# A change to a kernel

A Trainium2 kernel in raw Bass. Each change is traced through the code before it is run; then its result is given, and at the end why.

## The inputs

The reference program's inputs, by name, type and shape:

~~~text
L0_attn_x: float32 [4, 512, 512]
L0_attn_w_qkv: float32 [1536, 512]
L0_attn_w_proj: float32 [512, 512]
L0_attn_theta: float32 [16, 1, 32]
L0_ffn_w_gate: int8 [512, 2048]
L0_ffn_w_up: int8 [512, 2048]
L0_ffn_w_down: int8 [2048, 512]
L0_ffn_s_gate: float32 [2048]
L0_ffn_s_up: float32 [2048]
L0_ffn_s_down: float32 [512]
L1_attn_Wq: float32 [512, 512]
L1_attn_bq: float32 [512]
L1_attn_Wk: float32 [512, 512]
L1_attn_bk: float32 [512]
L1_attn_Wv: float32 [512, 512]
L1_attn_bv: float32 [512]
L1_attn_Wg: float32 [512, 512]
L1_attn_bg: float32 [512]
L1_ffn_gate_weight: float32 [32, 512]
L1_ffn_gate_up_proj: float32 [32, 384, 512]
L1_ffn_down_proj: float32 [32, 512, 192]
L1_ffn_similarity: float32 [32, 32]
~~~

## The kernel

This version passes the check below. Parts that the changes do not touch are left out, as marked.

~~~python
from contextlib import ExitStack, contextmanager
import concourse.bass as bass
from concourse import mybir
from concourse.alu_op_type import AluOpType as ALU
import numpy as np
F32 = mybir.dt.float32
F16 = mybir.dt.float16
I8 = mybir.dt.int8
I16 = mybir.dt.int16
I32 = mybir.dt.int32
U32 = mybir.dt.uint32
ACT = mybir.ActivationFunctionType
# ... lines 13 to 15 left out
KD = DIM // P
BATCH, SEQ = 4, 512
TOK = BATCH * SEQ
NT = TOK // P
# ... lines 20 to 23 left out
EXPERTS, TOPK, PRIM, DFF = 32, 8, 4, 192
WS = 16.0
FS = 64.0
EPS = 1e-5
NBLK = TOK * TOPK // P + EXPERTS - 1
NSLOT = 8
NG = 8
# ... lines 31 to 34 left out
XROW = DIM + EXPERTS
ROWS = TOK + P
# ... lines 37 to 61 left out
def build(nc, ins, out):
    ctx = ExitStack()
    with ctx:
# ... lines 65 to 69 left out
        XT = sb("XT", [P, 2, KD, TOK], F16)
# ... lines 71 to 143 left out
        kC, qC, gC, kvC, cumC, a1C, onesC = (r.take([SEQ], F32) for _ in range(7))
# ... lines 145 to 148 left out
        biasC = small[:, 84:100]
        kb16, vb16 = small[:, 100:104], small[:, 104:108]
        Wslot = Region(ARENA).take([NSLOT * 2 * WCOLS], F16)
        ROWS_B = TB * TOPK
        r = Region(ARENA)
        oneR = [[r.take([P], F16) for _ in range(ROWS_B)]] * 2
        oneV = [[r.take([4 * P], F16) for _ in range(ROWS_B)]] * 2
# ... lines 156 to 175 left out
        blkidx = r.take([NBLK], I32)
# ... lines 177 to 184 left out
        before = [r.take([TB, EXPERTS], F16) for _ in range(BATCH + 1)]
# ... lines 186 to 192 left out
        xg = [r.take([XROW], I32) for _ in range(NG)]
# ... lines 194 to 201 left out
        xrows = nc.dram_tensor("x_rows", (ROWS, XROW), I32, kind="Internal").ap()
        acc = [nc.dram_tensor(f"acc{i}", (ROWS, DIM), F32, kind="Internal").ap() for i in range(2)]
        bank = [ctx.enter_context(nc.psum_tensor(f"bank{i}", [P, 512], F32)) for i in range(8)]
# ... lines 205 to 221 left out
        kc_ready, vc_ready, qc_ready, gc_ready, kc_sb, qc_sb, gc_sb, kvc, a1_ready, a_ready, at_ready = (sem(n) for n in (
            "kc_ready", "vc_ready", "qc_ready", "gc_ready", "kc_sb", "qc_sb", "gc_sb", "kvc", "a1_ready", "a_ready", "at_ready"))
# ... lines 224 to 236 left out
        w_in, xg_in, y_out = sem("w_in"), [sem(f"xg_in{i}") for i in range(NG)], [sem(f"y_out{i}") for i in range(2)]
# ... lines 238 to 244 left out
        def w_piece(k):
            return ins["wqkv"][:, k, :], WS, 1536, Wqkv[:, 0, k, :], Wqkv[:, 1, k, :]
        pieces = [xt_piece(0, 0), w_piece(0), w_piece(1), xt_piece(0, 1), w_piece(2), w_piece(3)]
        for k in range(KD):
            pieces.append((ins["wproj"][:, k, :], WS, 512, Wproj[:, 0, k, :], Wproj[:, 1, k, :]))
        pieces += [xt_piece(b, kk) for b in range(1, BATCH) for kk in range(2)]
# ... lines 251 to 283 left out
        def load_words(engine, k, lo, hi):
            at = k.key[0] * 2 + lo
            _, words = nc.values_load_multi_w_load_instructions(packs[0:1, bass.ds(at, hi - lo)], (engine,), min_val=0, max_val=(1 << 31) - 1)
# ... lines 287 to 297 left out
        def _(sp):
# ... lines 299 to 344 left out
            def prep_load(n, s):
                e = ins["w_exp"][bass.ds(n, 1)].rearrange("a p n -> (a p) n")
                sp.dma_start(prepraw[s % 4], e[:, (s % 2) * HALF:(s % 2 + 1) * HALF]).then_inc(wp_raw[s % 4], 16)
            def prep_store(n, s):
                e = wsp[bass.ds(n, 1)].rearrange("a p j n -> (a p) j n")
                sp.dma_start(e[:, :, (s % 2) * HALF:(s % 2 + 1) * HALF], prepout[:, s % 2]).then_inc(wp_out[s % 2], 16)
            sp.dma_start(biasC, ins["bias_c"]).then_inc(c_small, 16)
# ... lines 352 to 370 left out
            with sp.Fori(1, BATCH - 1) as g:
# ... lines 372 to 375 left out
            for m in range(NM):
                sp.wait_ge(wp_lo, (BATCH - 1) * NM + m + 1)
                prep_store((BATCH - 1) * 8 + m // 2, m)
                if m + 4 < NM:
                    prep_load((BATCH - 1) * 8 + (m + 4) // 2, m + 4)
# ... lines 381 to 386 left out
            sp.wait_ge(gate_ready, BATCH * NM)
# ... lines 388 to 397 left out
            sp.dma_start(xrows[TOK:ROWS, 0:DIM], zeros.bitcast(I32)).then_inc(acc_init, 16)
            sp.dma_start(xrows[TOK:ROWS, DIM:XROW], zeros[:, 0:EXPERTS].bitcast(I32)).then_inc(acc_init, 16)
            sp.dma_start(acc[0][TOK:ROWS, :], zeros).then_inc(acc_init, 16)
            for t in range(ROWS // P):
                sp.dma_start(acc[1][t * P:(t + 1) * P, :], zeros).then_inc(acc_init, 16)
            cwcols = xrows[0:TOK, DIM:XROW].rearrange("(t p) n -> p t n", p=P)
            def store_rows(b):
                for tt in range(TB):
                    t = b * TB + tt
                    sp.wait_ge(x_lo, 2 * NT + t + 1)
                    sp.dma_start(xrows[t * P:(t + 1) * P, 0:DIM], hl4[tt].rearrange("p a n -> p (a n)").bitcast(I32)).then_inc(xr_out[tt], 16)
# ... lines 409 to 412 left out
            for b in range(BATCH - 2):
# ... lines 414 to 422 left out
            sp.wait_ge(logit_ready, BATCH)
            for tt in range(TB):
                sp.wait_ge(xr_out[tt], 16 * BATCH)
# ... lines 426 to 459 left out
        def _(pe):
# ... lines 461 to 467 left out
            def proj(t, j, dst, done):
                tk = bass.ds(t * P, P)
# ... lines 470 to 576 left out
            def ffn(g, first):
                for m in range(NM):
# ... lines 579 to 581 left out
                    tk = bass.ds(g * SEQ, SEQ)
# ... lines 583 to 617 left out
            with pe.Fori(1, BATCH) as g:
                ffn(g, False)
            order = ((1, kc_ready, 0), (2, vc_ready, 1), (0, qc_ready, 2), (3, gc_ready, 5))
            def gate_proj(s, n):
                j, done, b = order[n]
                g, et = s // KD, s % KD
                tk = bass.ds(g * SEQ, SEQ)
# ... lines 625 to 630 left out
                if n == 3:
                    pe.wait_ge(gc_sb, s)
# ... lines 633 to 651 left out
                pe.wait_ge(xt_new, 2 * NT + (b + 1) * TB)
                for tt in range(TB):
                    t = b * TB + tt
                    mm = three(bank[6][:, tt * EXPERTS:(tt + 1) * EXPERTS], lambda a, k: XT[:, a, k, t * P:(t + 1) * P],
                               lambda c, k: gwH[:, c, k, :])
                mm.then_inc(logit_ready, 1)
            def second_choices(b):
                pe.wait_ge(oh_ready, b + 1)
                for tt in range(TB):
                    mm = pe.transpose(bank[6][:, tt * P:(tt + 1) * P], oneh[:, tt, PRIM:TOPK, :].rearrange("p r e -> p (r e)"), ident32[:, :])
                mm.then_inc(ohT_ready, 1)
            def similarities(b):
                pe.wait_ge(bd_ready, 1)
                pe.wait_ge(ohT_sb, b + 1)
                for tt in range(TB):
                    mm = pe.matmul(bank[6][:, tt * P:(tt + 1) * P], ohT[:, tt, :], bdsim[:, :], start=True, stop=True)
                mm.then_inc(simrow_ready, 1)
            def ranks(b):
                pe.wait_ge(d_const, 16 * 14)
                pe.wait_ge(mask_ready, b + 1)
                d, m = rank_bank(b), mask.rearrange("p t e -> p (t e)")
                pe.matmul(d, tri[:, :], m, start=True, stop=False)
                for j in range(1, TB):
                    pe.matmul(d[:, j * EXPERTS:], ones[:, :], m[:, 0:(TB - j) * EXPERTS], start=False, stop=False)
                pe.matmul(d, ones[:, :], before[b].rearrange("p t e -> p (t e)"), start=False, stop=True).then_inc(rank_ready, 1)
            def slot_sums(b, lo=0, hi=TB * TOPK):
                for i in range(lo, hi):
                    n = b * ROWS_B + i
                    pe.wait_ge(onehot_ready, n + 1)
                    pe.wait_ge(row_pool if i % 2 == 0 else row_act, n // 2 + 1)
                    width = 4 * P if n == 0 else (b + 1) * P
                    one = i % len(oneR[b])
                    pe.matmul(bank[7][:, 0:width], oneR[b][one], oneV[b][one][:, 0:width],
                              start=n == 0, stop=n == BATCH * ROWS_B - 1).then_inc(onehot_used, 1)
            pe.wait_ge(wc_lo, len(wc_pieces))
            pe.wait_ge(silu_ready, BATCH * NM)
            pe.wait_ge(f_ready, BATCH * NM)
            for s in range(BATCH * KD):
                q, et = s // KD, s % KD
                if et == 0:
                    pe.wait_ge(xt_new, NT + (q + 1) * TB)
                gate_proj(s, 0)
                if et == 1 and q >= 2:
                    ranks(q - 2)
                if et == 2:
                    norm_transposes(q, 1)
                gate_proj(s, 1)
                if et == 2:
                    norm_transposes(q, 2)
                if et == 3 and q >= 1:
                    second_choices(q - 1)
                gate_proj(s, 2)
                if s > 0:
                    back(s - 1)
                if et == 2:
                    norm_transposes(q, 3)
                if et == 3 and q >= 1:
                    similarities(q - 1)
                gate_proj(s, 3)
                if et == 1:
                    norm_transposes(q, 0)
                if et == 2 and q >= 1:
                    logits(q - 1)
                if et == 3 and q >= 2:
                    slot_sums(q - 2)
            back(BATCH * KD - 1)
            for tt in range(TB):
                norm_transposes(BATCH, tt)
            ranks(2)
            logits(3)
            second_choices(3)
            similarities(3)
            slot_sums(2, 0, 12)
            ranks(3)
            pe.matmul(bank[1][0:EXPERTS, 0:1], before[BATCH][:, 0, :], ones[:, 0:1], start=True, stop=True).then_inc(cnt_ready, 1)
            pe.wait_ge(nb_ready, 1)
            pe.matmul(bank[2][0:EXPERTS, 0:1], upper[0:EXPERTS, :], nb[0:EXPERTS, 0:1], start=True, stop=True)
            pe.matmul(bank[3][0:1, 0:EXPERTS], nb[0:EXPERTS, 0:1], upper[0:EXPERTS, :], start=True, stop=True).then_inc(end_ready, 1)
            slot_sums(2, 12, ROWS_B)
            pe.wait_ge(ended_ready, 1)
            pe.matmul(bank[4][0:1, 0:NBLK], ones[0:EXPERTS, 0:1], ended[0:EXPERTS, 0:NBLK], start=True, stop=True)
            pe.matmul(bank[5][:, 0:NBLK], short[0:EXPERTS, :], ended[0:EXPERTS, 0:NBLK], start=True, stop=True).then_inc(rows_ready, 1)
            slot_sums(3)
            pe.wait_ge(slots_ready, 1)
            for c in range(4):
                mm = pe.transpose(bank[6][:, :].bitcast(F16)[:, c * P:(c + 1) * P], slots[:, c * P:(c + 1) * P], ident16[:, :])
            mm.then_inc(slotsT_ready, 1)
            pe.wait_ge(slotsT_sb, 1)
            for c in range(4):
                mm = pe.matmul(bank[5][:, 0:NBLK], slotsT[:, c, :], pick[:, c, 0:NBLK], start=c == 0, stop=c == 3)
            mm.then_inc(blk_ready, 1)
            def gather_transposes(k):
                pe.wait_ge(xg_in[k.u % NG], k.use(NG) * 16 + 16)
                if not k.before(2):
                    pe.wait_ge(xt_sb, k.i - 1)
                d = bank[k.u % 2][:, :].bitcast(F16)
                for c in range(2 * KD):
                    mm = pe.transpose(d[:, c * P:(c + 1) * P], xg[k.u % NG].bitcast(F16)[:, c * P:(c + 1) * P], ident16[:, :])
                mm.then_inc(xt_ready, 1)
            def weights(sl, j, c0, n):
                return Wslot[:, bass.ds(sl * (2 * WCOLS) + (j * WCOLS + c0), n)]
            def gate_up(k, sl, some):
                d = bank[2 + k.u % 2][:, 0:2 * DFF]
                for a, b, kd in some:
                    mm = pe.matmul(d, xTb[k.u % 2][:, a * KD + kd, :], weights(sl, b, kd * 2 * DFF, 2 * DFF),
# ... lines 757 to 807 left out
        def _(dve):
            own = Steps(dve, v_step)
            def split_lo(src, scale, hi, lo):
                return dve.scalar_tensor_tensor(lo, src, scale, hi, ALU.mult, ALU.subtract)
# ... lines 812 to 821 left out
            def tile(t):
                return X[:, bass.ds(t, 1), :].rearrange("p a n -> p (a n)")
            def split_piece(n):
                dve.wait_ge(w_hi, n + 1)
                src, scale, width, hi, lo = pieces[n]
                split_lo(slot(n), scale, hi, lo).then_inc(w_split, 1)
# ... lines 828 to 852 left out
            def rotate(t, j):
# ... lines 854 to 859 left out
                c = bass.ds(t % TB, 1)
                if isinstance(t, int) and t < TB:
                    dve.wait_ge(cos_done, t + 1)
                for n, tab in enumerate((cosT, sinT)):
                    i = dve.scalar_tensor_tensor(dst[:, :, n * HD:(n + 1) * HD], heads(bank[j][:, :]), 1 / WS,
# ... lines 865 to 879 left out
            def residual_a(t):
                dve.wait_ge(y_ready, t + 1)
                dve.scalar_tensor_tensor(resA, bank[4][:, :], 1 / WS, tile(t), ALU.mult, ALU.add).then_inc(r_ready, 1)
# ... lines 883 to 887 left out
            def attention(t, first, last):
# ... lines 889 to 896 left out
                kp = keep[:, bass.ds(t, 1)]
# ... lines 898 to 933 left out
            dve.wait_ge(x_in, 16 * BATCH)
# ... lines 935 to 947 left out
            def ffn(g, first):
                n0 = g * TB + (NT - TB)
                for m in range(NM):
# ... lines 951 to 961 left out
                    split_lo(prepraw[m % 4], WS, prepout[:, m % 2, 0, :], prepout[:, m % 2, 1, :]).then_inc(wp_lo, 1)
                    if first and m % 2 == 0:
                        dve.wait_ge(wc_hi, m // 2 + 1)
                        dve.wait_ge(d_conv, min(m // 2 + 1, 4))
                        split_lo(wcraw, WS, wc_pieces[m // 2][1], wc_pieces[m // 2][2]).then_inc(wc_lo, 1)
# ... lines 967 to 979 left out
            with own.loop(1, BATCH, 2 * TB) as g:
# ... lines 981 to 983 left out
            own.did(dve.tensor_scalar(kb16, biasC[:, KD:2 * KD], 1 / WS, None, ALU.mult))
            own.did(dve.tensor_scalar(vb16, biasC[:, 2 * KD:3 * KD], WS, None, ALU.mult))
# ... lines 986 to 990 left out
            def running_sum(s):
                et = s % KD
                dve.wait_ge(vc_ready, s + 1)
                dve.wait_ge(kc_sb, s + 1)
                if s > 0:
                    dve.wait_ge(cum_ready, s)
                dve.scalar_tensor_tensor(kvC, bank[1][:, :], vb16[:, et:et + 1], kC, ALU.add, ALU.mult).then_inc(kvc, 1)
                dve.wait_ge(kvc, s + 1)
                dve.wait_ge(a_ready, s)
                dve.tensor_tensor_scan(cumC, onesC, kvC, 0.0, ALU.mult, ALU.add).then_inc(cum_ready, 1)
            def residual(s):
                g, cols = s // KD, slice(s % KD * P, (s % KD + 1) * P)
                dve.wait_ge(at_ready, s + 1)
                if s % KD == 0:
                    dve.wait_ge(x_new, 2 * NT - TB + (g + 1) * TB)
                dve.tensor_tensor(resC[:, :, cols], bank[4][:, :].rearrange("p (t n) -> p t n", t=TB),
                                  X[:, g * TB:(g + 1) * TB, cols], ALU.add).then_inc(res_added, 1)
            def norms(q):
                if q == 0:
                    dve.wait_ge(r_ready, 2 * NT)
                else:
                    dve.wait_ge(res_added, q * KD)
                for tt in range(TB):
                    ln_stats(resC[:, tt, :], tt)
            B3 = [P, TB, EXPERTS]
            def choices(b):
# ... lines 1017 to 1031 left out
                dve.tensor_tensor(oneh.rearrange("p t r e -> p (t r) e"), iota.unsqueeze(1).to_broadcast([P, ROWS_B, EXPERTS]),
                                  idxf.rearrange("p t r -> p (t r)").unsqueeze(2).to_broadcast([P, ROWS_B, EXPERTS]),
# ... lines 1034 to 1038 left out
            def candidates(b):
                dve.wait_ge(oh_ready, b + 1)
                dve.wait_ge(simrow_sb, b + 1)
                for j in range(PRIM):
                    pr = prod[:, :, 0:PRIM, :]
                    step(dve.tensor_tensor(pr, simrow, oneh[:, :, j:j + 1, :].to_broadcast([P, TB, PRIM, EXPERTS]), ALU.mult))
                    step(dve.tensor_reduce(cand[:, :, :, j], pr, AX, ALU.add))
            def combine(b):
                step(dve.tensor_reduce(best, cand, AX, ALU.max))
                step(dve.tensor_tensor(ind, cand, best.unsqueeze(3).to_broadcast([P, TB, PRIM, PRIM]), ALU.is_equal))
                step(dve.tensor_scalar(rem, ind[:, :, :, 0], -1.0, 1.0, ALU.mult, ALU.add))
                for j in range(1, PRIM):
                    step(dve.tensor_tensor(ind[:, :, :, j], ind[:, :, :, j], rem, ALU.mult))
                    if j < PRIM - 1:
                        step(dve.tensor_tensor(rem, rem, ind[:, :, :, j], ALU.subtract))
                step(dve.tensor_scalar(best, best, 0.5, None, ALU.is_lt))
                step(dve.tensor_tensor(coef[:, :, PRIM:TOPK], top8[:, :, PRIM:TOPK], best, ALU.mult))
                step(dve.tensor_tensor(wmv, top8[:, :, PRIM:TOPK], coef[:, :, PRIM:TOPK], ALU.subtract))
                step(dve.tensor_tensor(ind, ind, wmv.unsqueeze(3).to_broadcast([P, TB, PRIM, PRIM]), ALU.mult))
                step(dve.tensor_reduce(wtmp, ind.rearrange("p t s q -> p t q s"), AX, ALU.add))
                step(dve.tensor_tensor(coef[:, :, 0:PRIM], top8[:, :, 0:PRIM], wtmp, ALU.add))
                step(dve.tensor_tensor(prod.rearrange("p t r e -> p (t r) e"), oneh.rearrange("p t r e -> p (t r) e"),
                                       coef.rearrange("p t r -> p (t r)").unsqueeze(2).to_broadcast([P, ROWS_B, EXPERTS]), ALU.mult))
                if b >= 2:
                    dve.wait_ge(cw_out[b % 2], 16 * (b // 2))
                dve.tensor_reduce(comb[b % 2], prod.rearrange("p t r e -> p t e r"), AX, ALU.add).then_inc(comb_ready, 1)
                dve.wait_ge(comb_ready, b + 1)
                if b == 0:
                    own.did(dve.memset(before[0], 0.0))
                step(dve.tensor_scalar(mask, comb[b % 2], 0.0, None, ALU.is_gt))
                step(dve.tensor_reduce(msum, mask.rearrange("p t e -> p e t"), AX, ALU.add))
                dve.tensor_tensor(before[b + 1], before[b], msum.unsqueeze(1).to_broadcast(B3), ALU.add).then_inc(mask_ready, 1)
            def places(b):
                dve.wait_ge(mask_ready, b + 1)
                dve.wait_ge(rank_ready, b + 1)
                if b > 0:
                    dve.wait_ge(onehot_used, b * ROWS_B)
                rank = rank_bank(b).rearrange("p (t e) -> p t e", t=TB).unsqueeze(2)
                step(dve.tensor_tensor(prod, oneh, rank.to_broadcast([P, TB, TOPK, EXPERTS]), ALU.mult))
                step(dve.tensor_reduce(rk, prod, AX, ALU.add))
                step(dve.tensor_scalar(rhi, rk, -63.5, 1 / P, ALU.add, ALU.mult))
                step(dve.tensor_scalar(rhi, rhi, MAGIC, MAGIC, ALU.add, ALU.subtract))
                own.did(dve.scalar_tensor_tensor(rlo, rhi, -float(P), rk, ALU.mult, ALU.add))
                step(dve.scalar_tensor_tensor(vcol, rhi, float(EXPERTS), idxf, ALU.mult, ALU.add))
                own.did(dve.tensor_scalar(rneg, rlo, -1.0, -1.0, ALU.mult, ALU.add))
                step(dve.tensor_scalar(rlo, rlo, 1.0, None, ALU.add))
                dve.memset(idle[:, :], 0.0).then_inc(list_ready, 1)
                step(dve.tensor_scalar(coef, coef, 0.0, None, ALU.is_gt))
                step(dve.scalar_tensor_tensor(vcol, vcol, 1.0, coef, ALU.add, ALU.mult))
            def one_hots(b, lo=0, hi=TB * TOPK):
                for i in range(lo, hi):
                    t, j = i // TOPK, i % TOPK
                    n, ring = b * ROWS_B + i, len(oneV[b])
                    if i >= ring:
                        dve.wait_ge(onehot_used, n - ring + 1)
                    width = 4 * P if n == 0 else (b + 1) * P
                    dve.tensor_scalar(oneV[b][i % ring][:, 0:width], iota512[:, 0:width], vcol[:, t, j:j + 1],
                                      pay[:, b * TB + t:b * TB + t + 1], ALU.is_equal, ALU.mult).then_inc(onehot_ready, 1)
            for s in range(BATCH * KD):
                q, et = s // KD, s % KD
                if et == 1 and q >= 2:
                    if q == 2:
                        dve.wait_ge(d_const, 16 * 14)
                    places(q - 2)
                if et == 2 and q >= 2:
                    one_hots(q - 2, ROWS_B // 2, ROWS_B)
                running_sum(s)
                if s > 0:
                    residual(s - 1)
                if et == 0:
                    norms(q)
                if s == 1:
                    dve.wait_ge(r_small, 16 * 2)
                    dve.wait_ge(w_hi, NPA + 1)
                    split_lo(gwraw.rearrange("p k n -> p (k n)"), WS, gwH[:, 0].rearrange("p k n -> p (k n)"),
                             gwH[:, 1].rearrange("p k n -> p (k n)")).then_inc(r_small, 1)
                if et == 1 and q >= 2:
                    one_hots(q - 2, 0, ROWS_B // 2)
                if et == 2 and q >= 1:
                    choices(q - 1)
                if et == 3 and q >= 1:
                    candidates(q - 1)
                    if q < BATCH - 1:
                        combine(q - 1)
            residual(BATCH * KD - 1)
            norms(BATCH)
            combine(2)
            places(2)
            choices(3)
            one_hots(2, 0, 12)
            candidates(3)
            combine(3)
            one = slice(0, EXPERTS)
            dve.wait_ge(cnt_ready, 1)
            step(dve.tensor_scalar(cnt[one, :], bank[1][one, 0:1], 1.0, 63.5, ALU.max, ALU.add))
            step(dve.tensor_scalar(cnt[one, :], cnt[one, :], 1 / P, MAGIC, ALU.mult, ALU.add))
            step(dve.tensor_scalar(nb[one, 0:1], cnt[one, :], MAGIC, None, ALU.subtract))
            dve.tensor_scalar(short[one, :], nb[one, 0:1].to_broadcast([EXPERTS, P]), -float(EXPERTS), base[one, :],
                              ALU.mult, ALU.add).then_inc(nb_ready, 1)
            one_hots(2, 12, ROWS_B)
            places(3)
            dve.wait_ge(end_ready, 1)
            step(dve.tensor_copy(endc[one, :], bank[2][one, 0:1]))
            dve.tensor_scalar(ended[one, 0:NBLK], iotab[one, :], endc[one, :], None, ALU.is_ge).then_inc(ended_ready, 1)
            own.did(dve.tensor_scalar(ends[0:1, :], bank[3][0:1, 0:EXPERTS], 1.0, None, ALU.add))
            one_hots(3, 0, 8)
            dve.wait_ge(rows_ready, 1)
            eflat = eblk.rearrange("p g j -> p (g j)")
            own.did(dve.memset(eflat[0:1, NBLK:], 0.0))
            own.did(dve.memset(packs[0:1, 0:1], 0))
            step(dve.tensor_scalar(eflat[0:1, 0:NBLK], bank[4][0:1, 0:NBLK], float(EXPERTS - 1), None, ALU.min))
            halves = packs.bitcast(I16).rearrange("p (g h) -> p g h", h=4)
            threes = eblk[0:1, :, 0:6].rearrange("p g (h j) -> p g h j", j=3)
            own.did(dve.scalar_tensor_tensor(last2[0:1, :], eblk[0:1, :, 7], 32.0, eblk[0:1, :, 6], ALU.mult, ALU.add))
            step(dve.scalar_tensor_tensor(pairs[0:1], threes[:, :, :, 2], 32.0, threes[:, :, :, 1], ALU.mult, ALU.add))
            own.did(dve.scalar_tensor_tensor(halves[0:1, :, 1:3], pairs[0:1], 32.0, threes[:, :, :, 0], ALU.mult, ALU.add))
            own.did(dve.tensor_copy(halves[0:1, :, 3], last2[0:1, :]))
            own.did(dve.scalar_tensor_tensor(halves[0:1, 1:20, 0], last2[0:1, 0:19], 32.0, eblk[0:1, 0:19, 5], ALU.mult, ALU.add))
            for c in range(4):
                own.did(dve.scalar_tensor_tensor(pick[:, c, 0:NBLK], bank[5][:, 0:NBLK], colneg[:, c:c + 1], blkneg[:, 0:NBLK],
                                                 ALU.add, ALU.is_equal))
            own.settle()
            dve.memset(idle[:, :], 0.0).then_inc(blk_done, 1)
            one_hots(3, 8)
            dve.wait_ge(onehot_used, NT * TOPK)
            dve.tensor_copy(slots, bank[7][:, :]).then_inc(slots_ready, 1)
# ... lines 1165 to 1168 left out
            dve.scalar_tensor_tensor(blkidx, vzero, float(TOK), bank[5][:, 0:NBLK], ALU.add, ALU.add).then_inc(tables_ready, 1)
# ... lines 1170 to 1175 left out
            def expert_block(k, fresh, last=False):
# ... lines 1177 to 1180 left out
                cw = xg[k.u % NG].bitcast(F32)[:, DIM:XROW][:, bass.ds(expert_of(mine["packs"], k.u), 1)]
# ... lines 1182 to 1198 left out
        def _(act):
            def hi_piece(n):
                act.wait_ge(*landed(n))
                src, scale, width, hi, lo = pieces[n]
                act.activation(hi, slot(n), ACT.Copy, scale=scale).then_inc(w_hi, 1)
            def copy(dst, src, scale=1.0):
                return act.activation(dst, src, ACT.Copy, scale=scale)
            def tile(t):
                return X[:, bass.ds(t, 1), :].rearrange("p a n -> p (a n)")
            def xt_copy(n, t, src):
                act.wait_ge(xt_trans, n + 1)
                copy(XT[:, :, :, bass.ds(t * P, P)].rearrange("p a k n -> p (a k) n"),
                     src[:, :].bitcast(F16).rearrange("p (c n) -> p c n", c=2 * KD)).then_inc(xt_new, 1)
            def sines(c):
# ... lines 1213 to 1216 left out
                act.activation(cosT[:, c, :], cosT[:, c, :], ACT.Sin, scale=-1.0, bias=mhalf[:, 2:3]).then_inc(cos_done, 1)
# ... lines 1218 to 1230 left out
            def v_copy(t):
                act.wait_ge(v_proj, t + 1)
                copy(V, bank[0][:, :], 1 / WS).then_inc(v_ready, 1)
# ... lines 1234 to 1281 left out
            def ffn(g, first):
                n0 = g * TB + (NT - TB)
                for m in range(NM):
                    s = g * NM + m
                    act.wait_ge(gate_ready, s + 1)
                    act.activation(sgB[:, m % 2, :], bank[0][:, :], ACT.Silu, scale=s_gateT[:, m:m + 1]).then_inc(silu_ready, 1)
# ... lines 1288 to 1292 left out
                    copy(prepout[:, m % 2, 0, :], prepraw[m % 4], WS).then_inc(wp_hi, 1)
                    if first and m % 2 == 0:
# ... lines 1295 to 1297 left out
                        copy(wc_pieces[m // 2][1], wcraw, WS).then_inc(wc_hi, 1)
# ... lines 1299 to 1313 left out
            with act.Fori(1, BATCH) as g:
                ffn(g, False)
            act.wait_ge(c_small, 17)
            def high_half(q, tt):
                n = 2 * NT - TB + q * TB + tt
                act.wait_ge(ln_rstd, n + 1)
                act.activation(tile(n % NT), resC[:, tt, :], ACT.Identity, scale=rstd[:, tt, 1:2], bias=rstd[:, tt, 2:3]).then_inc(x_new, 1)
                act.wait_ge(x_new, n + 1)
                act.wait_ge(xt_trans, 2 * NT - TB if q == 0 else n - TB + 1)
                if q == 0:
                    act.wait_ge(wc_lo, len(wc_pieces))
                if q >= 2:
                    act.wait_ge(xr_out[tt], 16 * (q - 1))
                copy(hl4[tt][:, 0, :], tile(n % NT)).then_inc(x_hi, 1)
            def row_hots(b, lo, hi):
                act.wait_ge(list_ready, b + 1)
                first, last = (b * ROWS_B + lo) // 2, (b * ROWS_B + hi) // 2
                for m in range(first, last + 1):
                    if m < last:
                        i = 2 * m + 1 - b * ROWS_B
                        if m >= 2:
                            act.wait_ge(row_act, m - 1)
                        act.activation(away[m % 2], iota512[:, 0:P], ACT.Abs, bias=rneg[:, i // TOPK, i % TOPK:i % TOPK + 1]).then_inc(abs_done, 1)
                    if m > first:
                        i, ring = 2 * m - 1 - b * ROWS_B, len(oneR[b])
                        if i >= ring:
                            act.wait_ge(onehot_used, b * ROWS_B + i - ring + 1)
                        act.wait_ge(abs_done, m)
                        act.activation(oneR[b][i % ring], away[(m - 1) % 2], ACT.Relu, scale=-1.0, bias=1.0).then_inc(row_act, 1)
            def norm_copy(q, tt):
                n = 2 * NT - TB + q * TB + tt
                xt_copy(n, n % NT, bank[3])
            def exponentials(b):
                act.wait_ge(exp_in, b + 1)
                pr = probs.rearrange("p t e -> p (t e)")
                act.activation(pr, pr, ACT.Exp, scale=1 / WS).then_inc(exp_out, 1)
            def choices_copy(b):
                act.wait_ge(ohT_ready, b + 1)
                copy(ohT.rearrange("p t n -> p (t n)"), bank[6][:, :]).then_inc(ohT_sb, 1)
            def similarities_copy(b):
                act.wait_ge(simrow_ready, b + 1)
                copy(simrow.rearrange("p a b c -> p (a b c)"), bank[6][:, :]).then_inc(simrow_sb, 1)
            for s in range(BATCH * KD):
                q, et = s // KD, s % KD
                if et == 2:
                    norm_copy(q, 0)
                act.wait_ge(kc_ready, s + 1)
                act.wait_ge(kvc, s)
                act.activation(kC, bank[0][:, :], ACT.Identity, scale=1 / (WS * WS), bias=kb16[:, et:et + 1]).then_inc(kc_sb, 1)
                if et == 3 and q >= 2:
                    row_hots(q - 2, 8, 20)
                if et == 3 and q >= 1:
                    choices_copy(q - 1)
                if et == 1:
                    for tt in range(TB):
                        high_half(q, tt)
                if s == 1:
                    act.wait_ge(r_small, 16 * 2)
                    copy(gwH[:, 0].rearrange("p k n -> p (k n)"), gwraw.rearrange("p k n -> p (k n)"), WS).then_inc(w_hi, 1)
                if et == 2:
                    norm_copy(q, 1)
                    if q >= 2:
                        row_hots(q - 2, 0, 8)
                    norm_copy(q, 2)
                act.wait_ge(qc_ready, s + 1)
                act.wait_ge(a1_ready, s)
                act.activation(qC, bank[2][:, :], ACT.Identity, scale=1 / WS, bias=biasC[:, et:et + 1]).then_inc(qc_sb, 1)
                if et == 2:
                    norm_copy(q, 3)
                if et == 3 and q >= 2:
                    row_hots(q - 2, 20, ROWS_B)
                if et == 3 and q >= 1:
                    similarities_copy(q - 1)
                act.wait_ge(gc_ready, s + 1)
                act.activation(gC, bank[5][:, :], ACT.Sigmoid, scale=1 / WS, bias=biasC[:, 3 * KD + et:3 * KD + et + 1]).then_inc(gc_sb, 1)
                if et == 2 and q >= 1:
                    exponentials(q - 1)
            for tt in range(TB):
                high_half(BATCH, tt)
            for tt in range(TB):
                norm_copy(BATCH, tt)
            exponentials(3)
            choices_copy(3)
            similarities_copy(3)
            row_hots(2, 0, ROWS_B)
            row_hots(3, 0, ROWS_B)
            def ht_evac(k):
                act.wait_ge(ht_ready, k.i + 1)
                if not k.before(2):
                    act.wait_ge(blk_done, k.i)
                copy(hT[k.u % 2].rearrange("p c n -> p (c n)"), bank[4 + k.u % 2][:, :].bitcast(F16)[:, 0:3 * P]).then_inc(ht_sb, 1)
            def y_evac(k):
                act.wait_ge(blk_done, k.i + 2)
                if not k.before(8):
                    act.wait_ge(y_out[k.u % 2], k.use(2) * 16 - 48)
                copy(yD[k.u % 8], bank[6 + k.u % 2][:, :], 1 / (WS * WS)).then_inc(y_sb, 1)
            def expert_block(k, fresh, last=False):
                act.wait_ge(gu_ready, k.i + 1)
                if not k.before(2):
                    act.wait_ge(h_ready, k.i - 1)
                act.activation(sgD[k.u % 2], bank[2 + k.u % 2][:, 0:DFF], ACT.Silu, scale=1 / WS).then_inc(sg_ready, 1)
                if not k.before(1):
                    ht_evac(k.at(-1))
                act.wait_ge(h_ready, k.i + 1)
                if not k.before(2):
                    act.wait_ge(ht_ready, k.i - 1)
                copy(hB[k.u % 2][:, P:2 * P + 64], h32[k.u % 2]).then_inc(h_hi, 1)
                if not k.before(2):
                    y_evac(k.at(-2))
            every_block(act, 8, expert_block)
            ht_evac(Blk(0, NBLK - 1, 8))
            y_evac(Blk(0, NBLK - 2, 8))
            y_evac(Blk(0, NBLK - 1, 8))
            for t in range(NT):
                act.wait_ge(ln_rstd, 3 * NT + t + 1)
                act.activation(X[:, t, :], X[:, t, :], ACT.Identity, scale=rstd[:, t % TB, 1:2],
                               bias=rstd[:, t % TB, 2:3]).then_inc(out_ready, 1)
        @block.gpsimd
        def _(pool):
# ... lines 1433 to 1438 left out
            def tile(t):
                return X[:, bass.ds(t, 1), :].rearrange("p a n -> p (a n)")
# ... lines 1441 to 1491 left out
            def norms(n0, t0, hl, off):
                for tt in range(TB):
                    rstds(n0 + tt, tt)
                for tt in range(TB):
                    x_low(n0 + tt, t0 + tt, hl[:, (off + tt) % 2])
            with own.loop(0, BATCH - 1, TB) as g:
                norms(g * TB + NT, g * TB, hlB, 1)
            for j in range(2):
                pool.wait_ge(wp_out[j], 16 * EXPERTS)
            pool.wait_ge(gate_ready, BATCH * NM)
# ... lines 1502 to 1511 left out
            def product(s):
                pool.wait_ge(gc_sb, s + 1)
                pool.wait_ge(qc_sb, s + 1)
                pool.tensor_tensor(a1C, qC, gC, ALU.mult).then_inc(a1_ready, 1)
                pool.wait_ge(a1_ready, s + 1)
                pool.wait_ge(cum_ready, s + 1)
                if s >= 2:
                    pool.wait_ge(at_ready, s - 1)
                pool.tensor_tensor(aC[:, s % 2, :], a1C, cumC, ALU.mult).then_inc(a_ready, 1)
            def row_hots(b, lo, hi):
                pool.wait_ge(list_ready, b + 1)
                for i in range(lo, hi, 2):
                    t, j = i // TOPK, i % TOPK
                    n, ring = b * ROWS_B + i, len(oneR[b])
                    if i >= ring:
                        pool.wait_ge(onehot_used, n - ring + 1)
                    pool.tensor_scalar(oneR[b][i % ring], iota512[:, 0:P], rlo[:, t, j:j + 1], None, ALU.is_equal).then_inc(row_pool, 1)
            n0 = 2 * NT - TB
            for s in range(BATCH * KD):
                q, et = s // KD, s % KD
                if et == 0 and q < 2:
                    for tt in range(TB):
                        shifts(n0 + q * TB + tt, tt)
                if s == 1:
                    pool.wait_ge(sim_in, 16 * PRIM)
                    pool.affine_select(out=bdsim, in_=bdsim, compare_op=ALU.not_equal, fill=1.0, base=0,
                                       pattern=[[-1, P]], channel_multiplier=1).then_inc(bd_ready, 1)
                if et == 1:
                    for tt in range(TB):
                        x_low(n0 + q * TB + tt, (n0 + q * TB + tt) % NT, hl4[tt])
                if et == 2 and q >= 2:
                    row_hots(q - 2, 0, 16)
                if et == 3 and q >= 2:
                    row_hots(q - 2, 16, ROWS_B)
                product(s)
                if et == 0 and q >= 2:
                    for tt in range(TB):
                        shifts(n0 + q * TB + tt, tt)
            for tt in range(TB):
                shifts(n0 + BATCH * TB + tt, tt)
            for tt in range(TB):
                x_low(n0 + BATCH * TB + tt, NT - TB + tt, hl4[tt])
            row_hots(2, 0, ROWS_B)
            row_hots(3, 0, ROWS_B)
            def gather(i):
                if i >= NG:
                    pool.wait_ge(h_ready, i - NG + 1)
                pool.indirect_dma_start(xg[i % NG], None, xrows, bass.IndirectOffsetOnAxis(blkidx[:, i:i + 1], 0)).then_inc(xg_in[i % NG], 16)
            def scatter(i):
                pool.wait_ge(y_sb, i + 1)
                if i >= 2:
                    pool.wait_ge(y_out[i % 2], i // 2 * 16)
                pool.indirect_dma_start(acc[i % 2], bass.IndirectOffsetOnAxis(blkidx[:, i:i + 1], 0), yD[i % 8], None,
                                        compute_op=ALU.add).then_inc(y_out[i % 2], 16)
            pool.wait_ge(tables_ready, 1)
            for j in range(2):
                pool.wait_ge(cw_out[j], 16 * BATCH // 2)
            pool.wait_ge(acc_init, 16 * (3 + ROWS // P + NT))
            for j in range(TB):
                pool.wait_ge(xr_out[j], 16 * BATCH)
            for i in range(NG + AHEAD):
                gather(i)
            for i in range(NBLK):
                if i + NG + AHEAD < NBLK:
                    gather(i + NG + AHEAD)
                scatter(i)
            for t in range(NT):
                shifts(3 * NT + t, t % TB)
def _layouts(i):
    c = np.ascontiguousarray
    part = lambda a: c(a.reshape(a.shape[0] // P, P, -1).transpose(1, 0, 2))
    x = i["L0_attn_x"].reshape(TOK, DIM)
    d = {
        "x": part(x), "xT": part(x.T), "wqkv": part(i["L0_attn_w_qkv"].T), "wproj": part(i["L0_attn_w_proj"].T),
        "theta": c(i["L0_attn_theta"].reshape(DIM)),
        "w_gate": part(i["L0_ffn_w_gate"]).view(np.int32), "w_up": part(i["L0_ffn_w_up"]).view(np.int32),
        "w_down": part(i["L0_ffn_w_down"]).reshape(P, 4, 2048).view(np.int32),
        "s_gate": c(i["L0_ffn_s_gate"].reshape(NM, P).T), "s_up": c(i["L0_ffn_s_up"].reshape(NM, P).T),
        "s_down": c(i["L0_ffn_s_down"]),
        "wc": part(np.concatenate([i[f"L1_attn_W{n}"].T for n in "qkvg"], axis=1)),
        "bias_c": c(np.concatenate([i[f"L1_attn_b{n}"].reshape(KD, P).T for n in "qkvg"], axis=1)),
        "gate_w": part(i["L1_ffn_gate_weight"].T), "sim": c(i["L1_ffn_similarity"]),
    }
    gu = i["L1_ffn_gate_up_proj"].transpose(0, 2, 1).reshape(EXPERTS, KD, P, 2 * DFF).transpose(0, 2, 1, 3)
    dn = i["L1_ffn_down_proj"].transpose(0, 2, 1)
    d["w_exp"] = c(np.concatenate([gu.reshape(EXPERTS, P, KD * 2 * DFF), dn[:, 0:P],
                                   np.concatenate([dn[:, P:DFF], dn[:, P:DFF]], axis=1)], axis=2))
    return d
def _constants():
    start = 2.0 ** (-2.0 ** (-(np.log2(HEADS) - 3)))
# ... lines 1602 to 1612 left out
    return {
# ... lines 1614 to 1619 left out
        "c_pay": f(n[:, None] + P * np.arange(NT)[None, :] - TOK), "c_iotap": f(n[:, None]),
# ... lines 1621 to 1625 left out
def kernel(**inputs):
# ... lines 1627 to 1634 left out
    return np.ascontiguousarray(got.transpose(1, 0, 2)).reshape(BATCH, SEQ, DIM)
~~~

## The check

Each version is built for the chip and then run in the instruction-level simulator with its race detector on. The run must end, and the outputs must be finite and agree with the reference within bounds. A version can fail by a data race, a semaphore race, a deadlock, NaN or inf, wrong values, a read of memory that it has not written, or a refusal by the build. The simulator fills memory that was never written with NaN and refuses most reads of bytes that still belong to an earlier tile. The race detector takes semaphore waits and drains, with what follows from them, as order. Queue order serves between TensorE's matmuls and transposes, except in the row-tile case below; on another engine it does not order a compute instruction's write after an earlier compute instruction's read, whatever the distance. It also counts as data races, when nothing orders them, two engines on one PSUM bank and 32-partition quadrant, reads included; two matmuls from different row tiles of one tiling mode into one bank and quadrant; and two Pool instructions in which different Q7 cores both read or both write the same 16 partitions, the cores being counted from each operand's start partition. A wait on an engine's compute instruction covers its earlier compute instructions. Most reads of SBUF or PSUM bytes last written under another tensor's name are refused, padding included.

## Change 1, to the kernel above

~~~diff
--- before.py
+++ after.py
@@ -1556,7 +1556,7 @@
             def gather(i):
                 if i >= NG:
                     pool.wait_ge(h_ready, i - NG + 1)
-                pool.indirect_dma_start(xg[i % NG], None, xrows, bass.IndirectOffsetOnAxis(blkidx[:, i:i + 1], 0)).then_inc(xg_in[i % NG], 16)
+                pool.indirect_dma_start(xg[i % NG], None, xrows, bass.IndirectOffsetOnAxis(blkidx[:, i:i + 1], 0), bounds_check=TOK - 1, oob_is_err=False).then_inc(xg_in[i % NG], 16)
             def scatter(i):
                 pool.wait_ge(y_sb, i + 1)
                 if i >= 2:
~~~

### Trace

1. The diff has one hunk. In `gather(i)`, the indirect DMA into `xg[i % NG]` from `xrows`, indexed by `blkidx[:, i:i + 1]`, gains `bounds_check=TOK - 1, oob_is_err=False`. Buffers touched: the eight `xg` buffers (128 partitions × XROW = 512 + 32 = 544 int32). The semaphore `xg_in[i % NG]` and its increment of 16 are unchanged. `scatter(i)` gets no bound.

2. Operands and numbers. TOK = 4·512 = 2048, so the bound is 2047. `xrows` has ROWS = 2048 + 128 = 2176 rows. Rows 2048..2175 are legal rows of the tensor, yet they now lie above the bound. With `oob_is_err=False`, an index above 2047 is not an error and its row is not transferred. The destination stays SBUF and the DMA still leaves from Pool, where the Trainium skill places indirect DMAs.

3. Does any index exceed 2047? `c_pay` is `n + P * t - TOK`, so a real token carries token − 2048, from −2048 to −1. `oneV` multiplies this payload by an equality, and the slot sums accumulate in `bank[7]`, so a slot no token claims holds 0. The table is `blkidx = (vzero + float(TOK)) + bank[5]`. A real token yields 0..2047. An empty slot yields 2048 plus `vzero`, whose definition is left out; the name and the 128 extra rows both fit an index in 2048..2175. Every empty slot is therefore out of bounds now.

4. Are empty slots present in early blocks? NBLK = 2048·8/128 + 31 = 159, the worst case for rounding each expert up to whole blocks of 128. The count is `max(cnt, 1)` rounded up, so each expert's last block is usually partial. An expert averages at most 16384/32 = 512 rows, about four blocks. Blocks 0..7 would then include at least one expert's end, and an exact multiple of 128 would be chance. Trailing blocks past the last expert are wholly empty.

5. What wrote those rows before? Earlier, `xrows[TOK:ROWS, 0:DIM]` and `xrows[TOK:ROWS, DIM:XROW]` were filled from `zeros`, and the gather carried those zeros into the padding partitions. After the change nothing shown writes those partitions. For i = 0..7 each buffer is on its first trip: `if i >= NG` is false, and no printed line clears `xg`. For i = 8, `wait_ge(h_ready, 1)`, the buffer holds block 0's rows, so padding there keeps earlier tokens; at i = 158 it keeps rows from block 150 or older.

6. Does the semaphore still reach its count? `gather_transposes` waits for `k.use(NG) * 16 + 16`. The increment is attached to the DMA as a whole, and the Trainium skill says SWDGE has all 16 engines post whatever the shape. Nothing printed ties it to the number of rows moved, so a hang is not indicated.

7. Who reads the skipped partitions? `pe.transpose(d[:, c * P:(c + 1) * P], xg[k.u % NG].bitcast(F16)[:, c * P:(c + 1) * P], ident16[:, :])` takes all 128 partitions, with no mask by occupancy. In blocks 0..7 the skipped partitions hold either the simulator's NaN fill or, if the region lies over earlier storage, old bytes read as fp16. Old fp32 words read as halves would readily include patterns with all exponent bits set. The layout lines that would choose between these two are left out.

8. Could the damage stay confined to padding rows? Downstream `gate_up` uses `xTb` columns per token, so a row's garbage remains in its own row. The scatter sends it to `acc` rows from 2048 up, outside the tokens. If the transpose is evaluated as `in.T @ identity`, NaN·0 spreads over a whole feature for all 128 tokens. Even if it does not spread, non-finite values pass through PSUM, Silu and the products, which counts as NaN on the way.

9. Ordering check: the WAR wait on `h_ready`, the `xr_out` and `cw_out` waits, and the `acc_init` wait all stand. No new race comes from moving fewer bytes.

10. Weighing: the first certain difference is that padding partitions of the first eight gathers are never filled, while the PE transposes all 128. The forecast is NaN or inf on the way; a refused read of unwritten bytes is the next candidate, and a pass would need finite leftovers confined to padding.

Verdict before the run: it produces NaN or inf (chance of passing: 14 in 100).

### Result

The version produced NaN or inf.

~~~text
NonfiniteError: XT has 16 nonfinite elements, 0.09765625%
~~~

## Trying a fix

Step 5 found it: 16 is 0.09765625% of 16384, one 128 × 128 operand, and the name XT likely marks older storage under `xg`. Skipping rows is the change's purpose, so each buffer gets zeros before its first gather; later trips inherit what it then holds.

~~~diff
--- before.py
+++ after.py
@@ -1570,4 +1570,7 @@
             for j in range(TB):
                 pool.wait_ge(xr_out[j], 16 * BATCH)
+            for i in range(NG):
+                pool.memset(xg[i], 0).then_inc(bd_ready, 1)
+            pool.wait_ge(bd_ready, 1 + NG)
             for i in range(NG + AHEAD):
                 gather(i)
~~~

All eight buffers are zeroed before any gather, so skipped rows hold zeros or earlier finite tokens, and their results go to rows from `TOK` up. The memsets follow the waits that guarded the first DMA writes. `bd_ready` stands at 1; the printed waits for 1 precede `tables_ready`, so eight more increments are ordered after them. Risks are a left-out use of `bd_ready` and a left-out reader of the padding rows; both look unlikely. Chance of passing: 86 in 100.

The patched version passed the check.

The run confirms that bytes left in skipped partitions were the fault. The patch cures it and keeps the bound; the patched version was not run on a chip. Every first gather now waits for all eight memsets. Later padding rows can carry earlier tokens instead of zeros, combination weights included. That `XT` names older storage under `xg`, and that nothing else uses `bd_ready` or reads the padding rows, remain guesses at left-out lines.

## Why change 1 failed

A gather that skips a row leaves that destination partition as it was, so something else has to fill it before an instruction reads all 128. Before the change the rows of `xrows[TOK:ROWS]`, written from `zeros`, did so through the gather.

Harm on a chip is unclear: garbage in padding rows ends in `acc` rows from 2048 up if it stays in its row, but the Trainium skill gives a transpose as `out = in.T @ identity`, through which a NaN could spread.

The trace in hindsight. The forecast was right. Steps 3 and 5 decided it, and both hold. Step 7 left two sources open, the NaN fill or older bytes; 16 bad elements in a tile of 16384 favour older bytes, since one partition of fill gives 128. Step 3 rested on the left-out `vzero`, step 4 on a likely distribution of tokens, and step 7 on the left-out layout. Step 8's question of spreading through the transpose stays open. The first run stopped at nonfinite elements, not at a refused read, which settles the alternative named in step 10. The patched version passed with stale finite rows still possible in later blocks, which agrees with step 8's view that finite leftovers stay in the padding.

To carry over. When a bound is added to an indirect gather that drops rows silently, check whether any index, padding included, can lie above it, and whether anything else fills the destination partitions that later instructions read in full.
